# A change to a kernel

A Trainium2 kernel in raw Bass. Each change is traced through the code before it is run; then its result is given, and at the end why.

## The inputs

From the reference program:

~~~python
kernel_name = 'mk_seq_preln_d1_jaxref_r4_3ef11b'
_drawn_inputs = setup_inputs
def setup_inputs(seed: int=0):
    np.random.seed(seed)
    _w = jnp.asarray
    def _L0_attn_setup():
        import jax, jax.numpy as jnp
        import numpy as np
        HIDDEN = 1024
        NUM_HEADS = 32
        HEAD_DIM = HIDDEN // NUM_HEADS
        B, S = (2, 256)
        def _alibi_slopes(n):
            start = 2.0 ** (-2.0 ** (-(np.log2(n) - 3)))
            return np.array([start ** (i + 1) for i in range(n)], dtype=np.float32)
        key = jax.random.key(seed)
        k1, k2, k3, k4 = jax.random.split(key, 4)
        hidden_states = jax.random.normal(k1, (B, S, HIDDEN), jnp.float32)
        Wq = jax.random.normal(k2, (HIDDEN, HIDDEN), jnp.float32) * 0.02
        Wkv = jax.random.normal(k3, (HIDDEN, 2 * HEAD_DIM), jnp.float32) * 0.02
        Wo = jax.random.normal(k4, (HIDDEN, HIDDEN), jnp.float32) * 0.02
        return {'hidden_states': hidden_states, 'Wq': Wq, 'Wkv': Wkv, 'Wo': Wo}
    _L0_attn_in = _L0_attn_setup()
    def _L0_ffn_setup():
        import jax, jax.numpy as jnp
        import numpy as np
        IN_FEATURES = 1024
        def _dequantize(qweight, scale, zero_point):
            N, K_packed = qweight.shape
            groups = K_packed // 3
            p = qweight.reshape(N, groups, 3)
            v0 = p[:, :, 0] & 63
            v1 = p[:, :, 0] >> 6 & 63
            v2 = p[:, :, 1] & 63
            v3 = p[:, :, 2] & 63
            unpacked = jnp.stack([v0, v1, v2, v3], axis=2).reshape(N, groups * 4)
            unpacked = unpacked[:, :IN_FEATURES]
            return (unpacked.astype(jnp.float32) - zero_point) * scale
        key = jax.random.key(seed)
        k1, k2, k3, k4, k5 = jax.random.split(key, 5)
        x = jax.random.normal(k1, (8, 512, 1024), dtype=jnp.float32)
        qweight = jax.random.randint(k2, (1024, 768), 0, 1024, dtype=jnp.int32)
        weight_scale = jax.random.uniform(k3, (1024, 1), dtype=jnp.float32) * 0.02 + 0.001
        weight_zero_point = jax.random.uniform(k4, (1024, 1), dtype=jnp.float32) * 63.0
        bias = jax.random.normal(k5, (1024,), dtype=jnp.float32)
        return {'x': x, 'qweight': qweight, 'weight_scale': weight_scale, 'weight_zero_point': weight_zero_point, 'bias': bias}
    _L0_ffn_in = _L0_ffn_setup()
    _d = {'L0_attn_hidden_states': _L0_attn_in['hidden_states'], 'L0_attn_Wq': _L0_attn_in['Wq'], 'L0_attn_Wkv': _L0_attn_in['Wkv'], 'L0_attn_Wo': _L0_attn_in['Wo'], 'L0_ffn_qweight': _L0_ffn_in['qweight'], 'L0_ffn_weight_scale': _L0_ffn_in['weight_scale'], 'L0_ffn_weight_zero_point': _L0_ffn_in['weight_zero_point'], 'L0_ffn_bias': _L0_ffn_in['bias']}
    _x0 = _d['L0_attn_hidden_states']
    _d['L0_attn_hidden_states'] = jax.random.normal(jax.random.fold_in(jax.random.key(seed), 1), (4, 512, 1024), dtype=_x0.dtype)
    del _x0
    return _d
def setup_inputs(seed=0):
    import zlib
    import numpy as np
    out = dict(_drawn_inputs(seed))
    spreads = {}
    factors = {}
    for name, (base, spread) in spreads.items():
        noise = np.random.default_rng([zlib.crc32(name.encode()), seed]).standard_normal(out[name].shape)
        drawn = base * np.exp(spread * noise) if base else spread * noise
        out[name] = jnp.asarray(drawn.astype(out[name].dtype))
    for name, factor in factors.items():
        out[name] = (out[name] * factor).astype(out[name].dtype)
    return out
~~~

## The kernel

This version passes the check below. Parts that the changes do not touch are left out, as marked.

~~~python
from contextlib import ExitStack
import concourse.bass as bass
import numpy as np
from concourse import mybir
ALU = mybir.AluOpType
ACT = mybir.ActivationFunctionType
F32 = mybir.dt.float32
F32R = mybir.dt.float32r
BF16 = mybir.dt.bfloat16
I32 = mybir.dt.int32
P = 128
B, S, D = 4, 512, 1024
HEADS, HD = 32, 32
ROWS = B * S
CK = D // P
# ... lines 16 to 37 left out
def at_least(eng, sem, value):
    if value <= 0:
        return
    eng.wait_ge(sem, value)
def layer(nc, x, x_t, wq, wkv, wo, qweight_t, rows, kpos, slopes, out_t, qh_d, ql_d, ext_d, wi_d, inv_d, o_d, st_d):
    ctx = ExitStack()
    with ctx:
        def sem(name):
            return ctx.enter_context(nc.semaphore(name))
        def tensors(stack, side="left"):
            def sb(name, shape, dt=F32):
                return stack.enter_context(nc.sbuf_tensor(name, shape, dt, side=side))
            return sb
        sb = tensors(ctx)
# ... lines 52 to 55 left out
        sb = tensors(outer)
# ... lines 57 to 60 left out
        mh, ml = sb("mh", [16, 2, P], F32R), sb("ml", [16, 2, P], F32R)
        with ExitStack() as stage:
            junk = tensors(stage)("junk", [P, D])
        spill = sb("spill", [P, PT_COLS], BF16)
        sums = sb("sums", [P, S])
        with ExitStack() as stage:
            sb = tensors(stage)
            xt0 = sb("xt0", [P, 2 * CK, S], F32R)
            qst = [xt0[:, 4 * i:4 * i + 4, :] for i in range(4)]
            wqh, wql = sb("wqh", [P, CK, D], F32R), sb("wql", [P, CK, D], F32R)
            wkv2 = sb("wkv2", [P, CK, P], F32R)
            kv = sb("kv", [64, S])
            raw_kv = sb("raw_kv", [P, CK, 64])
            xs = sb("xs", [P, CK, S])
            xin = sb("xin", [P, 3, D])
            with ExitStack() as early:
                raw = tensors(early)("raw", [P, 2 * CK, S])
            xt1 = sb("xt1", [P, 2 * CK, S], F32R)
# ... lines 79 to 84 stand in the diff
            qh, ql = sb("qh", [P, 2, S], F32R), sb("ql", [P, 2, S], F32R)
            qw, qi = sb("qw", [P, D], I32), sb("qi", [P, D], I32)
            ssq = sb("ssq", [P, 4])
            turned_st = sb("turned_st", [2 * TPB, P])
            wt = sb("wt", [P, D], F32R)
        with ExitStack() as stage:
            sb = tensors(stage)
            sb("place_of_q", [P, 2 * CK, S])
            pt = [sb(f"pt{i}", [P, 4, PT_ROW]) for i in range(2)]
            o_st = sb("o_st", [P, S])
        sb = tensors(ctx, "right")
        sb("to_512_bytes", [P, 40])
        woh, wol = sb("woh", [P, CK, D], F32R), sb("wol", [P, CK, D], F32R)
        o_a = sb("o_a", [P, CK, 2, S], F32R)
        ob, inv_b = sb("ob", [P, 4, S]), sb("inv_b", [P, 2, S])
        pr = sb("pr", [P, 2, S], F32R)
        acc = sb("acc", [P, S])
        ysn = sb("ysn", [P, S])
        outer.close()
        sb = tensors(ctx)
# ... lines 105 to 130 left out
        xs_in = [sem(f"xs_in{c}") for c in range(CK)]
# ... lines 132 to 138 left out
        ln_stats, ln_aggr, ln_std, ln_rstd = (sem(n) for n in ("ln_stats", "ln_aggr", "ln_std", "ln_rstd"))
# ... lines 140 to 151 left out
        mx_clear = sem("mx_clear")
        s_done, max_done, mt_done, mh_done, ml_done = (sem(n) for n in ("s_done", "max_done", "mt_done", "mh_done", "ml_done"))
        st_done, exp_done, cut_done, add_done = sem("st_done"), sem("exp_done"), sem("cut_done"), sem("add_done")
        v_done, pv_done, o_taken, sums_taken, inv_done = (
            sem(n) for n in ("v_done", "pv_done", "o_taken", "sums_taken", "inv_done"))
        o_out, inv_out = sem("o_out"), sem("inv_out")
        wo_in = [sem(f"wo_in{i}") for i in range(4)]
        wo_hi, wo_lo = sem("wo_hi"), sem("wo_lo")
        rows_in, zs_done, share_done = sem("rows_in"), sem("zs_done"), sem("share_done")
        wi_in, wi_freed = [sem(f"wi_in{m}") for m in range(CK)], sem("wi_freed")
        x2_in = [[sem(f"x2_in{i}{h}") for h in range(2)] for i in range(2)]
        o_in = [sem(f"o_in{i}") for i in range(4)]
        inv_in = [sem(f"inv_in{i}") for i in range(2)]
        inv_1_in = [sem(f"inv_1_in{i}") for i in range(6)]
        o_norm, o_hi, o_lo = (sem(n) for n in ("o_norm", "o_hi", "o_lo"))
        tile_done, evicted = sem("tile_done"), sem("evicted")
        acc_done, pr_hi, pr_lo, summed = (sem(n) for n in ("acc_done", "pr_hi", "pr_lo", "summed"))
# ... lines 169 to 174 stand in the diff
        IN_ORDER = tuple(range(TPB)) + BY_ACT
        APART = {6: qi[:, :].bitcast(F32), 7: qw[:, :].bitcast(F32)}
        CENTRE = {4: (0, 1), 5: (2, 3), 6: (4, 5), 7: (6, 7)}
        TURN_M = (2, 3, 3)
        UNPACK = {2: 0, 6: 1}
        EARLY = {3: (4, 0, 4), 4: (0, 4, 8), 5: (0, 12, 8), 6: (0, 20, 8), 7: (0, 28, 4)}
        TURN_IN = ((5, 3), (4, 0), (4, 0))
        x_rows = x.rearrange("b s d -> (b s) d")
        xt_v = x_t.rearrange("b c p q -> b p c q")
        qw_v = qweight_t.rearrange("(a p j) n -> a j p n", a=2, j=3)
# ... lines 185 to 194 stand in the diff
        def xt(b, low):
            return (xt0 if b % 2 == 0 else xt1)[:, CK * low:CK * low + CK, :]
        def x_tile(T):
            return APART[T] if T in APART else xin[:, T % 3, :]
        def x_landed(T):
            if T in APART:
                return x_apart[T % 2], 16
            return x_in[T % 3], 16 * sum(i % 3 == T % 3 and i not in APART for i in range(T + 1))
        def bank(n):
            return n % 5 if n <= CK * LASTB else (n - CK * LASTB - 1) % 2
        def bank_before(n):
            return max((i for i in range(n) if bank(i) == bank(n)), default=-1)
        def qw_loads(e):
            return sum(i % 4 != 1 for i in range(e + 1))
        def scores_of(n):
            qb = n % 4
            return p_s[:, BANK[qb], BANK_AT[qb]:BANK_AT[qb] + (qb + 1) * P]
# ... lines 212 to 221 left out
        def tile_at(kind, t, m):
            return CK * PHASES.index((kind, t)) + m
# ... lines 224 to 229 left out
        def own_place(k):
            return {CK: 0, CK + 1: 1, CK + 2: 2, CK + 3: 3, CK + 6: 4, CK + 7: 5}.get(k)
# ... lines 232 to 251 left out
        def _(sp):
# ... lines 253 to 256 left out
            def load_x(T):
                before = max((i for i in range(T) if i % 3 == T % 3 and i not in APART), default=-1)
                if T not in APART and before in BY_ACT:
                    sp.wait_ge(sq_done, BY_ACT.index(before) + 1)
                elif T not in APART:
                    at_least(sp, ln_stats, 2 * before + 2)
                sp.dma_start(x_tile(T), x_rows[T * P:(T + 1) * P, :]).then_inc(x_landed(T)[0], 16)
            def load_xs(b, c):
                at_least(sp, x_lo, CK * (b - 1) + c + 1)
                sp.dma_start(xs[:, c, :], x_t[b, c]).then_inc(xs_in[c], 16)
# ... lines 267 to 278 left out
            def load_codes(e):
                if e % 4 != 1:
                    at_least(sp, unpacked, e)
                    sp.wait_ge(sq_done, BY_ACT.index(7) + 1)
                    sp.dma_start(qw[:, :], qw_v[e // 4, max(e % 4 - 1, 0)]).then_inc(qw_in, 16)
            def project(b):
                more = b < LASTB
                if more:
# ... lines 287 to 295 left out
                for m in range(CK):
                    if not more and m in (6, 7):
                        store_max(m - 6)
                    if not more and m in (2, 4, 6):
# ... lines 300 to 305 left out
                    if more and m == TURN_M[b] - 1:
                        store_stats(b + 1)
                    if more and m == TURN_M[b]:
# ... lines 309 to 312 left out
                    if m in UNPACK:
                        e = 2 * b + UNPACK[m]
                        sp.wait_ge(wt_done, e + 1)
                        sp.dma_start(wi_v[:, :, e, :], wt[:, :].bitcast(F32).rearrange("p (m n) -> p m n", m=CK)).then_inc(wt_out, 16)
                        if UNPACK[m] == 0:
# ... lines 318 to 385 left out
            def load_o(k):
# ... lines 387 to 392 left out
                elif 2 * CK <= k < 2 * CK + 4:
# ... lines 394 to 397 left out
            def load_inv(k):
                b, g = k // CK, k % CK
                sp.wait_ge(inv_out, 16 * (b + 1))
                if own_place(k) is not None:
                    sp.wait_ge(st_done, NU * (STEPS - 1 if own_place(k) < 4 else STEPS))
                elif 2 * CK <= k < 2 * CK + 2:
                    sp.wait_ge(o_lo, k - 3)
                else:
                    at_least(sp, o_norm, k - 5 if CK <= k < 2 * CK else k - 1)
                src = inv_d[b].rearrange("(j r) q -> j r q", j=4)[:, g:g + 1, :].to_broadcast([4, 32, S])
                sp.dma_start(inv_at(k), src).then_inc(inv_landed(k)[0], 16)
            def load_wi(m):
                if m < CK - 1:
                    sp.wait_ge(wi_freed, m + 1)
                else:
                    sp.wait_ge(tile_done, tile_at("o", 1, CK - 1) + 1)
                sp.dma_start(wi[:, m, :, :].bitcast(F32), wi_d[m]).then_inc(wi_in[m], 16)
            def store(t, m):
                sp.wait_ge(res_done, CK * t + m + 1)
# ... lines 417 to 422 stand in the diff
                load_x(T)
            for u in range(CK, 2 * CK):
                load_wq(u)
            for T in (6, 7, 3, 4, 5):
                load_x(T)
            for c in range(5):
                load_xs(1, c)
            store_stats(0)
            load_xs(1, 5)
            spread_stats(0)
            load_xs(1, 6)
            load_xs(1, 7)
            sp.dma_start(ext_d, slopes.rearrange("r h s -> r (h s)")).then_inc(ext_out, 16)
            for b in range(B):
                project(b)
            for s in range(STEPS):
                attend(s)
# ... lines 440 to 497 left out
        def _(pool):
# ... lines 499 to 503 left out
            def add(s, part):
                p = pt[s % 2]
                if part == 0:
                    pool.wait_ge(cut_done, 4 * s + 2)
                    pool.tensor_tensor(p[:, :, ADD_AT:ADD_AT + 3 * P], p[:, :, PT_AT[0] + P:PT_AT[0] + S],
                                       p[:, :, PT_AT[1]:PT_AT[1] + 3 * P], ALU.add).then_inc(add_done, 1)
                else:
# ... lines 511 to 513 left out
                    pool.tensor_tensor(to, to, p[:, :, PT_AT[2]:PT_AT[2] + 2 * P], ALU.add).then_inc(add_done, 1)
            def o_normal(k):
                pool.wait_ge(o_in[k % 4], 16 * (k // 4) + 16)
                pool.wait_ge(*inv_landed(k))
                pool.tensor_tensor(ob[:, k % 4, :], ob[:, k % 4, :], inv_at(k), ALU.mult).then_inc(o_norm, 1)
# ... lines 519 to 521 left out
            def add_x2(t, m):
                pool.wait_ge(evicted, tile_at("o", t, m) + 1)
                to = acc[:, :]
                if m == 1:
                    at_least(pool, pr_lo, 3 * (t - 1) + YSUM + 1 if t > 0 else 0)
                else:
                    pool.wait_ge(acc_done, 7 * t + m - 1)
                pool.tensor_tensor(to, x2_part(t, 0) if m == 1 else to, x2_part(t, m), ALU.add).then_inc(acc_done, 1)
            def add_square(t, m):
                k = CK * t + m
                pool.wait_ge(squared, k + 1)
                to = squares_of(t)
                if m > 1:
                    pool.wait_ge(sq_added, 7 * t + m - 1)
                elif t < LASTB:
                    at_least(pool, pre_done, CK * t)
                else:
                    pool.wait_ge(o_lo, CK * B)
                pool.tensor_tensor(to, xc_at(t, 0) if m == 1 else to, xc_at(t, m), ALU.add).then_inc(sq_added, 1)
            def y_low(m):
                k = CK * LASTB + m
# ... lines 543 to 549 stand in the diff
            pool.memset(pick[:, :], 1.0).then_inc(consts, 1)
            pool.memset(mask[:, :], ABOVE).then_inc(consts, 1)
            pool.memset(eps[:, :], EPS).then_inc(consts, 1)
            pool.wait_ge(consts, 5)
            pool.affine_select(out=ident[:, :], in_=ident[:, :], compare_op=ALU.not_equal, fill=1.0, base=0,
                               pattern=[[-1, P]], channel_multiplier=1).then_inc(consts, 1)
            own = mask[:, S - P:S]
            pool.affine_select(out=own, in_=own, compare_op=ALU.is_ge, fill=LOWEST, base=0,
                               pattern=[[-1, P]], channel_multiplier=1).then_inc(consts, 1)
            for at in (0, 8):
                pool.memset(pick[:, at:at + 7], 0.0).then_inc(consts, 1)
            pool.memset(mr[:, 0, 0:TPB], 0.0).then_inc(consts, 1)
            for m in mx:
                pool.memset(m[:, :], 0.0).then_inc(mx_clear, 1)
            pool.wait_ge(kv_in, 16)
            pool.wait_ge(kv_hi, 1)
            pool.tensor_tensor(wkv2[:, :, 64:P], raw_kv[:, :, :], wkv2[:, :, 0:64], ALU.subtract).then_inc(kv_lo, 1)
            for s in range(STEPS):
                cut(s, 0)
                cut(s, 1)
                add(s, 0)
                cut(s, 2)
                cut(s, 3)
                add(s, 1)
# ... lines 574 to 582 left out
                    if t == 1 and m > 4:
                        o_normal(2 * CK + m - 5)
                        o_low(2 * CK + m - 5)
                    if t == 2 and m > 3:
                        o_normal(3 * CK + m - 4)
                if t == 1:
                    for k in range(2 * CK + 3, 3 * CK):
                        o_normal(k)
                        o_low(k)
                if t == 2:
                    for k in range(3 * CK, 3 * CK + 4):
                        o_low(k)
                    for k in range(3 * CK + 4, 4 * CK):
                        o_normal(k)
                        o_low(k)
            for m in range(CK):
                y_low(m)
                if m in (2, 4, 6):
# ... lines 601 to 607 stand in the diff
            def mean():
                pe.wait_ge(consts, 9)
                pe.wait_ge(mx_clear, 2)
                for _ in range(6):
                    pe.matmul(p_mean[:, 0:P], share[:, :], mx[0][:, :], start=True, stop=True)
                for i in range(4):
                    pe.wait_ge(pair_done, i + 1)
                    last = pe.matmul(p_mean, share[:, :], pair[i], start=(i == 0), stop=(i == 3))
                last.then_inc(mean_done, 1)
            def turn_stats(b):
                pe.wait_ge(ln_rstd, TPB * (b + 1))
                at_least(pe, neg_mean, TPB * b)
                if b == 0:
                    pe.wait_ge(consts, 10)
                else:
                    pe.wait_ge(st_taken, b)
                if b == 1:
                    pe.wait_ge(x_mid, CK)
# ... lines 626 to 639 left out
            def queries(b, m, c, what):
                n, cols = CK * b + m, slice(m * P, (m + 1) * P)
                dst, wh, wl = p_q[bank(n)], wqh[:, c, cols], wql[:, c, cols]
                if what < 2:
                    if c == 0 and what == 0:
                        at_least(pe, q_freed, bank_before(n) + 1)
                    if b == 0:
                        pe.wait_ge((wq_hi, wq_lo)[what], WQ_ORDER.index(CK * (m // 4) + c) + 1)
# ... lines 648 to 706 left out
            def free_bank(s, at):
# ... lines 708 to 710 left out
                elif before >= 0:
                    k = before % RING
                    pe.wait_ge(exp_done, NU * (before // RING) + (k if k < TURN_AT else k - 1) + 1)
            def turn_max(s):
# ... lines 715 to 717 left out
                elif s == 1:
# ... lines 719 to 760 left out
            def attend(s):
                n, units, groups = 4 * (4 * s + AHEAD), 0, 0
                for what in ORDER:
# ... lines 764 to 768 left out
                    elif what == "x":
# ... lines 770 to 773 left out
                    elif what == "T":
# ... lines 775 to 790 left out
            def out_part(t, m, c):
# ... lines 792 to 803 left out
                elif (t, m) == (1, CK - 1):
# ... lines 805 to 884 left out
            for m in range(CK - 1):
                ffn_tile(LASTB, m)
                if m == 2:
                    over_features(LASTB, SQUARES)
            last_tile()
        @block.scalar
        def _(act):
            def std(T):
                act.wait_ge(ln_aggr, T + 1)
                act.activation(mv[:, T, 2:3], mv[:, T, 1:2], ACT.Sqrt, bias=eps[:, 0:1]).then_inc(ln_std, 1)
            def statistics(T):
                stat_mean(T)
                stat_deviation(T)
            def stat_mean(T):
                t, par = T % TPB, T // TPB % 2
                act.wait_ge(*x_landed(T))
                at_least(act, st_turned, T // TPB - 1)
# ... lines 902 to 911 stand in the diff
                               scale=1.0 / D).then_inc(ln_std, 1)
            def take_stats(b):
                act.wait_ge(st_turned, b + 1)
                at_least(act, st_out, 16 * b)
                act.copy(turned_st[:, :], turned_stats(b)).then_inc(st_taken, 1)
            def x_high(b, c):
                act.wait_ge(x_mid, CK * b + c + 1)
                if c == 0:
                    at_least(act, q_done, CK * (b - 1))
                act.copy(xt(b, 0)[:, c, :], xs[:, c, :]).then_inc(x_hi, 1)
            def wq_high(u):
                half, c = u // CK, u % CK
                act.wait_ge(raw_in[c], 16 * half + 16)
                act.copy(wqh[:, c, half * S:(half + 1) * S], raw[:, u, :]).then_inc(wq_hi, 1)
            def low_weights(b):
                act.wait_ge(kv_done, b + 1)
                at_least(act, kt_done, 4 * b)
                act.copy(kv[:, :], p_kv[64:P, :]).then_inc(kv_low, 1)
            def project(b):
                more = b < LASTB
# ... lines 932 to 934 left out
                for m in range(CK):
                    n = CK * b + m
                    if not more and m in (6, 7):
                        max_high(m - 6)
                    if not more and m == 5:
# ... lines 940 to 943 left out
                    if more and m == CK - 1:
                        for c in CENTRE[m]:
# ... lines 946 to 957 left out
                    if more and m < CK - 1:
                        for c in CENTRE.get(m, ()):
                            x_high(b + 1, c)
                    if m in UNPACK:
                        e = 2 * b + UNPACK[m]
# ... lines 963 to 1022 left out
            def pair_high(t, i):
# ... lines 1024 to 1026 left out
                elif i == YSUM:
# ... lines 1028 to 1031 left out
            def y_high(t, m):
# ... lines 1033 to 1035 left out
                elif m == 0 and t < LASTB:
                    act.wait_ge(tile_done, tile_at("f", t - 1, CK - 1) + 1)
                elif m == 0:
# ... lines 1039 to 1045 left out
            def deviation(t):
                act.wait_ge(summed, 3 * t + SQUARES + 1)
                if t == 0:
                    act.wait_ge(inv_out, 16 * B)
                else:
                    act.wait_ge(evicted, tile_at("f", t - 1, CK - 1) + 1)
                    act.wait_ge(ysn_done, t)
                act.activation(dev[:, :], p_var, ACT.Sqrt, bias=eps[:, 0:1]).then_inc(dev_done, 1)
            def chain(t):
                for m in range(0, CK, 2):
                    y_high(t, m)
                    y_high(t, m + 1)
                    if m == 2:
                        pair_high(t, YSUM)
                    square(t, m)
                    square(t, m + 1)
                pair_high(t, SQUARES)
                deviation(t)
# ... lines 1064 to 1070 stand in the diff
            act.dma_start(raw_kv[:, :, :], wkv.rearrange("p (c n) -> p c n", c=CK)).then_inc(kv_in, 16)
            act.dma_start(kt[R_BIAS:R_END, :], kpos).then_inc(kpos_in, 16)
            act.wait_ge(consts, 5)
            act.activation(mv[:, 0, 3:4], eps[:, 0:1], ACT.Sqrt).then_inc(table_in, 1)
            act.wait_ge(kv_in, 16)
            act.copy(wkv2[:, :, 0:64], raw_kv[:, :, :]).then_inc(kv_hi, 1)
            for c in range(CK):
                if c > 0:
                    x_high(0, c)
# ... lines 1080 to 1096 stand in the diff
            for b in range(B):
                project(b)
            for s in range(STEPS):
                attend(s)
            take_o(STEPS - 1)
            take_sums(B - 1)
            for k in range(CK, 2 * CK):
                o_high(k)
            act.wait_ge(max_done, 4 * HEADS_ALL)
            act.copy(share_r[:, :], share[:, :]).then_inc(share_done, 1)
            pair_high(0, MEAN)
            chain(0)
            for k in range(2 * CK, 3 * CK):
                if k == 2 * CK + 3:
                    pair_high(1, MEAN)
                o_high(k)
            chain(1)
            for k in range(3 * CK, 4 * CK):
                if k == 3 * CK + 2:
                    pair_high(2, MEAN)
                o_high(k)
# ... lines 1118 to 1124 stand in the diff
        @block.vector
        def _(dve):
            def moments(T):
                t, par = T % TPB, T // TPB % 2
                dve.wait_ge(*x_landed(T))
                for i in range(2):
                    dve.bn_stats(stats[:, T % 2, i, :], xin[:, T % 3, i * S:(i + 1) * S]).then_inc(ln_stats, 1)
                dve.wait_ge(ln_stats, 2 * T + 2)
                dve.bn_aggr(mv[:, T, 0:2], stats[:, T % 2, :, :].rearrange("p a b -> p (a b)")).then_inc(ln_aggr, 1)
            def rstd(T):
                t, par, n = T % TPB, T // TPB % 2, IN_ORDER.index(T)
                at_least(dve, st_turned, T // TPB - 1)
                dve.wait_ge(ln_std, n + 1)
                dve.reciprocal(mr[:, par, TPB + t:TPB + t + 1], mv[:, n % 4, 2:3]).then_inc(ln_rstd, 1)
            def centre(b, c):
                dve.wait_ge(xs_in[c], 16 * (b + 1))
                if b == 0:
                    dve.wait_ge(mean_done, 1)
                else:
                    dve.wait_ge(mean_in, 16 * b)
                dve.tensor_tensor(xs[:, c, :], xs[:, c, :], p_mean if b == 0 else mean_b[:, :],
                                  ALU.subtract if b == 0 else ALU.add).then_inc(x_mid, 1)
# ... lines 1147 to 1151 left out
            def wq_low(u):
                half, c = u // CK, u % CK
                dve.wait_ge(wq_hi, WQ_ORDER.index(u) + 1)
                at = (slice(None), c, slice(half * S, (half + 1) * S))
                dve.tensor_tensor(wql[at], raw[:, u, :], wqh[at], ALU.subtract).then_inc(wq_lo, 1)
            def unpack(e):
                dve.wait_ge(qw_in, 16 * qw_loads(e))
                at_least(dve, wt_done, e)
                dve.wait_ge(sq_done, BY_ACT.index(6) + 1)
                if e % 4 == 1:
                    dve.tensor_scalar(qi[:, :], qw[:, :], 6, 63, ALU.logical_shift_right, ALU.bitwise_and).then_inc(unpacked, 1)
                else:
                    dve.tensor_scalar(qi[:, :], qw[:, :], 63, None, ALU.bitwise_and).then_inc(unpacked, 1)
            def keys_values(b):
                cols = slice(b * S, (b + 1) * S)
                dve.wait_ge(kv_low, b + 1)
                dve.tensor_tensor(kv[:, :], kv[:, :], p_kv[0:64, :], ALU.add).then_inc(kv_sum, 1)
# ... lines 1169 to 1173 left out
                for r in (0, 32, 64):
                    dve.scalar_tensor_tensor(out=kt[r:r + 32, :], in0=kv[0:32, :], scalar=SCALE, in1=rstd_b[0:32, b % 2, :],
                                             op0=ALU.mult, op1=ALU.mult).then_inc(kt_done, 1)
                dve.tensor_tensor(kt[96:P, :], kv[32:64, :], rstd_b[32:64, b % 2, :], ALU.mult).then_inc(kt_done, 1)
                dve.wait_ge(kt_done, 4 * b + 3)
                dve.tensor_copy(kst[0:96, cols], kt[0:96, :]).then_inc(k_done, 1)
                dve.wait_ge(k_done, 2 * b + 1)
                dve.tensor_tensor(kst[64:96, cols], kt[64:96, :], kst[64:96, cols], ALU.subtract).then_inc(k_done, 1)
            def scaled_q(n):
                b, m = n // CK, n % CK
                dve.wait_ge(q_done, n + 1)
                dve.wait_ge(rstd_in, 16 * (b + 1))
                at_least(dve, ql_done, n - 1)
                dve.tensor_tensor(qt[:, m % 2, :], p_q[bank(n)], rstd_b[:, b % 2, :], ALU.mult).then_inc(q_freed, 1)
            def q_low(n):
                b, m = n // CK, n % CK
                dve.wait_ge(qh_done, n + 1)
                at_least(dve, q_out[m % 2], 32 * (n // 2))
                dve.tensor_tensor(ql[:, m % 2, :], qt[:, m % 2, :], qh[:, m % 2, :], ALU.subtract).then_inc(ql_done, 1)
            def project(b):
# ... lines 1194 to 1201 stand in the diff
                            if m == 6 and i == 2:
                                max_low(0)
                    if not more and m == 7:
                        max_low(1)
                    if more and m == CK - 1:
                        for c in CENTRE[m]:
                            centre(b + 1, c)
# ... lines 1209 to 1220 stand in the diff
                    if m == (3 if b == 0 else 1):
# ... lines 1222 to 1228 stand in the diff
                s, j, qb = n // 16, n // 4 % 4, n % 4
                if n == 0:
                    dve.wait_ge(mx_clear, 2)
                if n % 16 == 0:
                    at_least(dve, mt_done, s - 1)
                at_least(dve, max_done, n - 3)
                if qb != 1:
                    dve.wait_ge(s_done, n + 2 if qb == 0 else n + 1)
                keys = (qb + 1) * P
                dve.tensor_tensor_reduce(spill[:, SPILL_AT[qb]:SPILL_AT[qb] + keys], scores_of(n),
                                         mask[:, S - keys:S], 1.0, LOWEST, ALU.add, ALU.max,
                                         mx[s % 2][:, n % 16:n % 16 + 1]).then_inc(max_done, 1)
            def max_low(s):
                dve.wait_ge(mh_done, s + 1)
                at_least(dve, m_in[s % 2], 32 * (s // 2))
                dve.scalar_tensor_tensor(out=ml[:, s % 2, :], in0=turned_max(s)[0:16, :], scalar=-1.0, in1=mh[:, s % 2, :],
                                         op0=ALU.mult, op1=ALU.subtract).then_inc(ml_done, 1)
            def invert(b, part):
                dve.wait_ge(sums_taken, 2 * b + 2)
                of = slice(part * 32, part * 32 + 32)
                dve.reciprocal(sums[:, of], sums[:, of]).then_inc(inv_done, 1)
            def wo_low(h):
                dve.wait_ge(wo_hi, h + 1)
                dve.tensor_tensor(wo_half(wol, h), wo_half(ob, h), wo_half(woh, h), ALU.subtract).then_inc(wo_lo, 1)
            def attend(s):
                first = 4 * (4 * s + AHEAD)
# ... lines 1255 to 1261 stand in the diff
                    if i == 3 and 0 < s < STEPS - 1:
                        max_low(s + 1)
                    if i % 4 == 1 and s > GROUPS and s % GROUPS in (2, 3, 4, 5):
                        invert(s // GROUPS - 1, 4 * (s % GROUPS - 2) + i // 4)
                    if i == 9 and 0 <= s - 3 < HALVES:
                        wo_low(s - 3)
                    if i == 9 and s in (20, 22, 24, 26, 28):
                        o_normal((s - 20) // 2)
                    if i == 9 and s in (21, 23, 25, 27, 29):
                        o_low((s - 21) // 2)
                    if s == STEPS - 2 and i == 4:
                        o_normal(6)
                        o_low(5)
                        o_low(6)
                        o_normal(7)
                    if s == STEPS - 1 and i == 0:
                        o_low(7)
                        for k in range(CK, CK + 6):
                            o_normal(k)
            def o_normal(k):
                dve.wait_ge(o_in[k % 4], 16 * (k // 4) + 16)
                dve.wait_ge(*inv_landed(k))
                dve.tensor_tensor(o_normal_at(k), ob[:, k % 4, :], inv_at(k), ALU.mult).then_inc(o_norm, 1)
# ... lines 1285 to 1287 left out
            def evict_o(t, m):
# ... lines 1289 to 1291 left out
                dve.tensor_tensor(x2_part(t, m), x2_part(t, m), ring[u % 5], ALU.add).then_inc(evicted, 1)
# ... lines 1293 to 1296 left out
            def centre2(t, m):
# ... lines 1298 to 1301 left out
                elif t == LASTB and m < 6:
                    dve.wait_ge(o_lo, CK * B)
                elif t == LASTB:
                    dve.wait_ge(sq_added, 7 * t + max(m - 6, 1))
                elif k >= 3:
# ... lines 1307 to 1317 left out
            def sum_centred(t):
                dve.scalar_tensor_tensor(out=acc[:, :], in0=p_mean2, scalar=-float(CK), in1=acc[:, :],
                                         op0=ALU.mult, op1=ALU.add).then_inc(ys_raw, 1)
# ... lines 1321 to 1323 left out
                if i == 0:
                    sum_centred(t)
                if i == 1:
                    pair_low(t, YSUM)
                if t < LASTB:
                    y_low(t, 2 * i)
                    y_low(t, 2 * i + 1)
            def rstd2(t, half):
                dve.wait_ge(dev_done, t + 1)
                of = slice(half * S // 2, (half + 1) * S // 2)
                dve.reciprocal(dev[:, of], dev[:, of]).then_inc(rstd_done, 1)
            def sum_normal(t):
                dve.wait_ge(rstd_done, 2 * t + 2)
                dve.wait_ge(summed, 3 * t + YSUM + 1)
                if t == LASTB:
                    dve.wait_ge(pre_done, CK * t)
                dve.tensor_tensor(ysn[:, :], p_ysum, dev[:, :], ALU.mult).then_inc(ysn_done, 1)
# ... lines 1341 to 1347 stand in the diff
                at_least(dve, res_done, k - 1)
                if t == 2 and m < 2:
                    dve.wait_ge(o_lo, CK * B)
                dve.wait_ge(tile_done, u + 1)
                dve.scalar_tensor_tensor(out=scaled_at(t, m), in0=ring[u % 5], scalar=scal[:, m:m + 1], in1=dev[:, :],
                                         op0=ALU.mult, op1=ALU.mult).then_inc(evicted, 1)
            def finish(h):
                t, m = LASTB, CK - 1
# ... lines 1356 to 1362 stand in the diff
                dve.wait_ge(evicted, u + h + 1)
                dve.scalar_tensor_tensor(out=x2_part(t, m)[:, of], in0=scaled_at(t, m)[:, of],
# ... lines 1365 to 1371 stand in the diff
            for i in range(4):
                for c in (2 * i, 2 * i + 1):
                    dve.wait_ge(xs_in[c], 16)
                dve.tensor_tensor(pair[i], xs[:, 2 * i, :], xs[:, 2 * i + 1, :], ALU.add).then_inc(pair_done, 1)
            dve.wait_ge(mean_done, 1)
            dve.tensor_tensor(xt(0, 0)[:, 0, :], xs[:, 0, :], p_mean, ALU.subtract).then_inc(x_hi, 1)
            centre(0, 0)
# ... lines 1379 to 1393 stand in the diff
            for i in range(B):
                dve.tensor_copy(kst[R_BIAS:R_END, i * S:(i + 1) * S], kt[R_BIAS:R_END, :]).then_inc(kst_ext, 1)
            for b in range(B):
                project(b)
            for s in range(STEPS):
                attend(s)
            for m in range(3):
                evict_o(0, m)
            o_normal(CK + 6)
            o_normal(CK + 7)
            for m in range(3, CK):
                for k in (CK + 2 * m - 6, CK + 2 * m - 5):
                    if k < 2 * CK:
                        o_low(k)
                evict_o(0, m)
                if m < CK - 1:
                    for part in range(4):
                        invert(LASTB, 4 * (m - 3) + part)
            pair_low(0, MEAN)
            for t in (1, 2, 3):
# ... lines 1414 to 1422 left out
                if t == 1:
                    dve.wait_ge(rows_in, 16)
                    dve.scalar_tensor_tensor(out=zs[:, :], in0=scal[:, CK:2 * CK], scalar=-1.0, in1=scal[:, 0:CK],
                                             op0=ALU.mult, op1=ALU.mult).then_inc(zs_done, 1)
                    dve.wait_ge(zs_done, 1)
                sum_normal(t - 1)
                offset(t - 1, 0)
                pair_low(t, MEAN)
                offset(t - 1, 1)
                for m in range(CK):
                    evict_f(t - 1, m)
                    result(t - 1, m)
                    if t == LASTB and m < 4:
                        chain(t, m)
                    if (t, m) == (LASTB, 7):
                        pair_low(LASTB, SQUARES)
                    if m + 2 < CK:
                        offset(t - 1, m + 2)
# ... lines 1441 to 1446 stand in the diff
            for h in range(2):
                finish(h)
def build(nc, x, x_t, wq, wkv, wo, qweight_t, rows, kpos, slopes, out_t):
    qh_d = nc.dram_tensor("qh_d", [B, CK, P, S], F32, kind="Internal").ap()
    ql_d = nc.dram_tensor("ql_d", [B, CK, P, S], F32, kind="Internal").ap()
    ext_d = nc.dram_tensor("ext_d", [2, HEADS * S], F32, kind="Internal").ap()
    wi_d = nc.dram_tensor("wi_d", [CK, P, CK, P], F32, kind="Internal").ap()
    inv_d = nc.dram_tensor("inv_d", [B, P, S], F32, kind="Internal").ap()
    o_d = nc.dram_tensor("o_d", [B, CK, P, S], F32, kind="Internal").ap()
    st_d = nc.dram_tensor("st_d", [B, 2 * S], F32, kind="Internal").ap()
    layer(nc, x, x_t, wq, wkv, wo, qweight_t, rows, kpos, slopes, out_t, qh_d, ql_d, ext_d, wi_d, inv_d, o_d, st_d)
def feature_order():
    return np.array([S * (c // 4) + 4 * p + c % 4 for c in range(CK) for p in range(P)])
def slope_table():
    start = 2.0 ** (-2.0 ** (-(np.log2(HEADS) - 3)))
    slopes = np.array([start ** (i + 1) for i in range(HEADS)], dtype=np.float32)
    high = (slopes.view(np.uint32) & np.uint32(0xFFFFF000)).view(np.float32)
# ... lines 1464 to 1494 left out
~~~

## The check

Each version is built for the chip and then run in the instruction-level simulator with its race detector on. The run must end, and the outputs must be finite and agree with the reference within bounds. A version can fail by a data race, a semaphore race, a deadlock, NaN or inf, wrong values, a read of memory that it has not written, or a refusal by the build. The simulator fills memory that was never written with NaN and refuses most reads of bytes that still belong to an earlier tile. The race detector takes semaphore waits and drains, with what follows from them, as order. Queue order serves between TensorE's matmuls and transposes, except in the row-tile case below; on another engine it does not order a compute instruction's write after an earlier compute instruction's read, whatever the distance. It also counts as data races, when nothing orders them, two engines on one PSUM bank and 32-partition quadrant, reads included; two matmuls from different row tiles of one tiling mode into one bank and quadrant; and two Pool instructions in which different Q7 cores both read or both write the same 16 partitions, the cores being counted from each operand's start partition. A wait on an engine's compute instruction covers its earlier compute instructions. Most reads of SBUF or PSUM bytes last written under another tensor's name are refused, padding included.

## Change 1, to the kernel above

~~~diff
--- before.py
+++ after.py
@@ -79,6 +79,7 @@
             stats = sb("stats", [P, 2, 2, 6])
             mv = sb("mv", [P, 4, 4])
             mr = sb("mr", [P, 2, 2 * TPB])
+            sb("to_512_bytes_2", [P, 72])
             mean_b, rstd_b = sb("mean_b", [P, S]), sb("rstd_b", [P, 2, S])
             kt = sb("kt", [P, S])
             qt = sb("qt", [P, 2, S])
@@ -169,6 +170,7 @@
         centred, y_hi, y_lo, squared, sq_added = (sem(n) for n in ("centred", "y_hi", "y_lo", "squared", "sq_added"))
         ys_raw, dev_done, rstd_done, ysn_done = (sem(n) for n in ("ys_raw", "dev_done", "rstd_done", "ysn_done"))
         offset_done, pre_done, res_done = sem("offset_done"), sem("pre_done"), sem("res_done")
+        first_pre = sem("first_pre")
         stored = [[sem(f"stored{i}{h}") for h in range(2)] for i in range(2)]
         LASTB = B - 1
         BY_ACT = (6, 7, 4, 5) + tuple(range(2 * TPB, TILES))
@@ -185,10 +187,11 @@
         st_v = st_d.rearrange("b (i p) -> b i p", p=P)
         wi_v = wi_d.rearrange("m p e n -> p m e n")
         pair = (qt[:, 0, :], qt[:, 1, :], mean_b[:, :], rstd_b[:, 0, :])
-        LATER = {5: (8,), 6: (9,), 7: (10,)}
-        WQ_ORDER = [u for c in range(CK) for u in (c,) + LATER.get(c, ())] + [11, 12, 13, 14, 15]
+        LATER = {6: (8,), 7: (9,)}
+        WQ_ORDER = [u for c in range(CK) for u in (c,) + LATER.get(c, ())] + [10, 11, 12, 13, 14, 15]
         PHASES = (("o", 0), ("o", 1), ("f", 0), ("o", 2), ("f", 1), ("o", 3), ("f", 2), ("f", 3))
         MEAN, YSUM, SQUARES = range(3)
+        OWN = 2
         SPILL_AT = (0, P, 3 * P, 6 * P)
         BANK, BANK_AT = (0, 0, 1, 2), (0, P, 0, 0)
         BANK_LAST = (1, 1, 2, 3)
@@ -417,6 +420,7 @@
                 sp.dma_start(out_t[t, m], x2_part(t, m)).then_inc(stored[t % 2][m // 4], 16)
             for c in range(0, CK, 2):
                 load_xs(0, c)
+            sp.wait_ge(xs_in[3], 16)
             for u in range(CK):
                 load_wq(u)
             for T in range(3):
@@ -543,7 +547,7 @@
                 pool.wait_ge(y_hi, k + 1)
                 pool.tensor_tensor(y_part(LASTB, m, 1), xc_at(LASTB, m), y_part(LASTB, m, 0), ALU.subtract).then_inc(y_lo, 1)
             def add_offset(t, m):
-                pool.wait_ge(offset_done, m + 1)
+                pool.wait_ge(offset_done, m - OWN + 1)
                 pool.tensor_tensor(x2_part(t, m), x2_part(t, m), xc[:, m % 3, :], ALU.add).then_inc(pre_done, 1)
             pool.memset(ident[:, :], 0.0).then_inc(consts, 1)
             pool.memset(share[:, :], 1.0 / D).then_inc(consts, 1)
@@ -601,7 +605,7 @@
                     add_square(LASTB, m // 2)
             for m in range(4, CK):
                 add_square(LASTB, m)
-            for m in range(CK):
+            for m in range(OWN, CK):
                 add_offset(LASTB, m)
         @block.tensor
         def _(pe):
@@ -902,10 +906,15 @@
                 act.activation(junk[:, :], x_tile(T), ACT.Copy, scale=-1.0 / D,
                                accum_out=mr[:, par, t:t + 1]).then_inc(neg_mean, 1)
             def stat_deviation(T):
+                stat_squares(T)
+                stat_root(T)
+            def stat_squares(T):
                 t, par, n = T % TPB, T // TPB % 2, BY_ACT.index(T)
                 act.wait_ge(neg_mean, n + 1)
                 act.activation(junk[:, :], x_tile(T), ACT.Square, bias=mr[:, par, t:t + 1],
                                accum_out=ssq[:, n % 4:n % 4 + 1]).then_inc(sq_done, 1)
+            def stat_root(T):
+                n = BY_ACT.index(T)
                 act.wait_ge(sq_done, n + 1)
                 at_least(act, ln_rstd, n + 1)
                 act.activation(mv[:, n % 4, 2:3], ssq[:, n % 4:n % 4 + 1], ACT.Sqrt, bias=eps[:, 0:1],
@@ -1064,7 +1073,7 @@
             def offset(t, m):
                 act.wait_ge(ysn_done, t + 1)
                 act.wait_ge(sq_added, 7 * t + 7)
-                at_least(act, pre_done, CK * t + m - 2)
+                at_least(act, pre_done, CK * t + m - OWN - 2)
                 act.activation(xc[:, m % 3, :], ysn[:, :], ACT.Copy, scale=zs[:, m:m + 1]).then_inc(offset_done, 1)
             for c in range(1, CK, 2):
                 act.dma_start(xs[:, c, :], x_t[0, c]).then_inc(xs_in[c], 16)
@@ -1080,17 +1089,19 @@
                 wq_high(c)
                 if c == 5:
                     stat_mean(6)
+                if c == 5:
+                    stat_squares(6)
                 if c in (2, 3, 4, 5):
                     std(c - 2)
                 if c == 5:
-                    stat_deviation(6)
+                    stat_root(6)
                 if c == 6:
                     take_stats(0)
                 for u in LATER.get(c, ()):
                     wq_high(u)
                 if c == 6:
                     stat_mean(7)
-            for u in range(11, 2 * CK):
+            for u in range(10, 2 * CK):
                 wq_high(u)
             stat_deviation(7)
             statistics(4)
@@ -1118,7 +1129,7 @@
             chain(2)
             pair_high(3, MEAN)
             chain(3)
-            for m in range(CK):
+            for m in range(OWN, CK):
                 offset(LASTB, m)
             act.wait_ge(res_done, CK * B + 1)
             act.dma_start(out_t[LASTB, CK - 1][:, S // 2:S], x2_part(LASTB, CK - 1)[:, S // 2:S]).then_inc(stored[1][1], 16)
@@ -1194,8 +1205,6 @@
                 more = b < LASTB
                 for m in range(CK):
                     n = CK * b + m
-                    if m in UNPACK:
-                        unpack(2 * b + UNPACK[m])
                     if not more and m in EARLY:
                         for i in range(EARLY[m][2]):
                             maximum(EARLY[m][1] + i)
@@ -1209,12 +1218,17 @@
                             x_low(b + 1, c - 1)
                         x_low(b + 1, CK - 1)
                     scaled_q(n)
-                    if n < CK * B - 1:
-                        q_low(n)
+                    ahead = more and m < CK - 1 and m in CENTRE and m not in UNPACK
                     if b == 0 and m == 1:
                         rstd(7)
                         rstd(4)
                         rstd(5)
+                    elif m in UNPACK:
+                        unpack(2 * b + UNPACK[m])
+                    elif ahead:
+                        centre(b + 1, CENTRE[m][0])
+                    if n < CK * B - 1:
+                        q_low(n)
                     if 0 < b < LASTB and m in (0, 1):
                         for t in (2 * m, 2 * m + 1):
                             rstd(4 * b + 4 + t)
@@ -1222,7 +1236,8 @@
                         keys_values(b)
                     if more and m < CK - 1:
                         for c in CENTRE.get(m, ()):
-                            centre(b + 1, c)
+                            if not (ahead and c == CENTRE[m][0]):
+                                centre(b + 1, c)
                             if c > 0:
                                 x_low(b + 1, c - 1)
             def maximum(n):
@@ -1255,7 +1270,7 @@
                 for i in range(16):
                     if first + i < 4 * HEADS_ALL:
                         maximum(first + i)
-                    if s == 0 and i == 3:
+                    if s == 0 and i == 11:
                         q_low(CK * B - 1)
                     if s == STEPS - 2 and i == 0:
                         o_normal(5)
@@ -1341,7 +1356,7 @@
             def offset(t, m):
                 dve.wait_ge(ysn_done, t + 1)
                 dve.scalar_tensor_tensor(out=x2_part(t, m), in0=ysn[:, :], scalar=zs[:, m:m + 1], in1=x2_part(t, m),
-                                         op0=ALU.mult, op1=ALU.add).then_inc(pre_done, 1)
+                                         op0=ALU.mult, op1=ALU.add).then_inc(first_pre if t == LASTB else pre_done, 1)
             def evict_f(t, m):
                 u, k = tile_at("f", t, m), CK * t + m
                 dve.wait_ge(rstd_done, 2 * t + 2)
@@ -1356,7 +1371,7 @@
                 u, k, of = tile_at("f", t, m), CK * t + m, slice(h * S // 2, (h + 1) * S // 2)
                 if h == 0:
                     dve.wait_ge(res_done, k - 1)
-                    dve.wait_ge(pre_done, k + 1)
+                    dve.wait_ge(pre_done, k - OWN + 1)
                 dve.wait_ge(tile_done, u + h + 1)
                 dve.scalar_tensor_tensor(out=scaled_at(t, m)[:, of], in0=ring[(u + h) % 5][:, of], scalar=scal[:, m:m + 1],
                                          in1=dev[:, of], op0=ALU.mult, op1=ALU.mult).then_inc(evicted, 1)
@@ -1365,7 +1380,12 @@
                                          scalar=scal[:, 2 * CK + m:2 * CK + m + 1], in1=x2_part(t, m)[:, of],
                                          op0=ALU.add, op1=ALU.add).then_inc(res_done, 1)
             def result(t, m):
-                dve.wait_ge(pre_done, CK * t + m + 1)
+                if t < LASTB:
+                    dve.wait_ge(pre_done, CK * t + m + 1)
+                elif m < OWN:
+                    dve.wait_ge(first_pre, m + 1)
+                else:
+                    dve.wait_ge(pre_done, CK * t + m - OWN + 1)
                 dve.wait_ge(evicted, tile_at("f", t, m) + 1)
                 dve.scalar_tensor_tensor(out=x2_part(t, m), in0=scaled_at(t, m), scalar=scal[:, 2 * CK + m:2 * CK + m + 1],
                                          in1=x2_part(t, m), op0=ALU.add, op1=ALU.add).then_inc(res_done, 1)
@@ -1379,15 +1399,17 @@
             for c in range(CK):
                 wq_low(c)
                 x_low(0, c)
+                if c == 5:
+                    moments(3)
                 if c + 1 < CK:
                     centre(0, c + 1)
                 if c in (2, 3, 4, 5):
                     rstd(c - 2)
-                if c in (1, 2, 3, 4):
+                if c in (1, 2, 3):
                     moments(c - 1)
                 for u in LATER.get(c, ()):
                     wq_low(u)
-            for u in range(11, 2 * CK):
+            for u in range(10, 2 * CK):
                 wq_low(u)
             rstd(6)
             dve.wait_ge(kpos_in, 16)
@@ -1441,6 +1463,8 @@
             rstd2(LASTB, 0)
             rstd2(LASTB, 1)
             sum_normal(LASTB)
+            for m in range(OWN):
+                offset(LASTB, m)
             for m in range(CK - 1):
                 evict_f(LASTB, m)
                 result(LASTB, m)
~~~

### Trace

1. The hunks in diff order.
- Pad `to_512_bytes_2` [P, 72] after `mr`; `mean_b` through `wt` move up 288 bytes.
- New semaphore `first_pre`.
- `LATER`, `WQ_ORDER`, and `OWN = 2`.
- SP waits `xs_in[3]` before `load_wq`.
- Pool `add_offset` wait, and its loop starts at OWN.
- ACT `stat_deviation` split in two.
- ACT `offset` wait on `pre_done`.
- ACT startup order; ACT offset loop starts at OWN.
- DVE `project`: `unpack`, `rstd(7,4,5)` and one `centre` move between `scaled_q` and `q_low`.
- `q_low(31)` goes from i=3 to i=11 in `attend(0)`.
- DVE `offset` increments `first_pre` for LASTB; `finish` and `result` waits change.
- DVE startup: `moments(3)` at c=5, `range(10)`.
- DVE runs `offset(3,0)` and `offset(3,1)`.

2. Pad. `stats` has 24 floats, `mv` 16, `mr` 16: 56 floats, 224 bytes. With 288 that is 512. The pad is never accessed. The total cannot be formed because lines 52-60 are left out; growth is 288 bytes. Nothing reads a shifted tensor under another name. Overlap with the right-side tensors existed before; its guards are mostly left out.

3. SP wait. `xs_in[3]` gets its first 16 from `act.dma_start(xs[:, c, :], x_t[0, c])`, at the head of ACT with no wait in front. The second increment comes from `load_xs(1, 3)`, later on SP itself. Only one DMA can meet 16, and no cycle forms.

4. `WQ_ORDER` is now 0..6, 8, 7, 9, 10..15. ACT issues `wq_high` 0..5, 6, then 8, then 7, 9, and `range(10, 16)`. DVE `wq_low` goes the same way and waits `WQ_ORDER.index(u) + 1`, and PE indexes the same list. All sixteen appear once. Unit 8 is now produced after ACT's `take_stats(0)`, which needs PE's `turn_stats(0)`. Could PE ask for unit 8 before it turns the statistics? PE's startup order is in the left-out lines; this cannot be closed from print.

5. Startup at c=5. ACT: `x_high(0,5)`, `wq_high(5)`, `stat_mean(6)`, `stat_squares(6)` (neg_mean 1), then `std(3)` needing `ln_aggr` 4. DVE: `wq_low(5)` and `x_low(0,5)` need only ACT work before `std(3)`; then `moments(3)`, `centre(0,6)`, `rstd(3)`. SP's `load_x(3)` waits `ln_stats` 2, `load_x(4)` 4, `load_x(5)` 6; none needs 8. No cycle in the printed lines.
`moments(3)` rewrites `stats[:, 1]`, read by `bn_aggr` of tile 1, and queue order does not protect that. `rstd(2)` at c=4 waited `ln_std` 3, which follows `ln_aggr` 3, so the read is finished. For `moments(2)`, `rstd(1)` at c=3 is in front in the same way.

6. The split. `ln_std` order stays std 0..3, then root(6) as the fifth; `rstd(6)` has index 4 and waits 5. `stat_root(6)` waits `sq_done` 1 and `ln_rstd` 1 before it rewrites `mv[:, 0, 2:3]`. `stat_mean(7)` writes `junk` after the `sq_done` wait. These agree.

7. `project`, b=0, m=1. DVE now waits `ln_std` 8 (tile 5) before `q_low(1)`. Tile 5's ACT work is in a left-out part of ACT's `project`. In the passing order `rstd(5)` preceded `scaled_q(2)`, so that work cannot stand behind ACT's take of q(2), which needs `q_freed` 3. It may stand behind the take of q(1), which needs `q_freed` 2, and `scaled_q(1)` still comes first. Nothing before it on ACT is shown to need `ql_done` 2.

8. `unpack`. m=2 and m=6 each reach the `elif`, since `b == 0 and m == 1` excludes neither; e runs 0..7. Its waits `qw_in`, `wt_done` and `sq_done` are kept. ACT's conversion may stand before or after its take of q(n): `unpack` comes after `scaled_q` and before `q_low`, so either order proceeds. At b=3, m=6 it now follows maxima 20..27 and `scaled_q(30)`. SP blocks on `wt_done` 8 there, with `store_max(0)` and the m in (2,4,6) branch already issued. No printed score input stands behind that wait.

9. `centre`. `ahead` holds for m=4 and 5. m=4: centre 0, `q_low`, centre 1, `x_low` 0. m=5: centre 2, `q_low`, `x_low` 1, centre 3, `x_low` 2. `x_mid` counts keep channel order. Can `centre(b+1, 0)` before `q_low` close a cycle? It needs `mean_in`, from SP's spread at m=2 or 3, which needs PE's turn at (5,3) or (4,0). For n=5, `bank_before` is 0, so `q_freed` 1 suffices. ACT's `x_high(b+1, ...)` must already stand behind its take of q(n), or the old order would have hung. That take needs `scaled_q`, not `q_low(n)`. `qt` is safe: `scaled_q(n)` waits `ql_done` n-1, and `q_low(n)` waits `qh_done`.

10. `q_low(31)` at i=11. EARLY sums to 32, so the first maximum in `attend(0)` is 32 if AHEAD is 8. The delayed call now follows maxima 36..43 as well. A hang would need PE's scores for those to depend on something SP issues behind its wait for ql 31. Maxima 32..35 already had to finish first, and they belong to the same step of four heads. Per-head loads or PE units placed between would matter, and those lines are left out. `qt` and `ql` have no new printed writer in that stretch.

11. Last block. ACT offset m=2..7 raises `offset_done` to m-1; Pool waits `m - OWN + 1`, equal to m-1. Pool raises `pre_done` to 25 for m=2 and to 30 for m=7. ACT slot reuse: m=5 waits 24+5-2-2 = 25, which is `add_offset(2)` on slot 2; m=7 waits 27, which is `add_offset(4)` on slot 1. `result(3,2)` waits 25, `result(3,6)` 29, `finish` 31-2+1 = 30. `first_pre` has one incrementer and waits 1 and 2. Pool's increments follow DVE's 24, because `sum_normal(3)` waits `pre_done` 24 before `ysn_done` 4. The printed consumers `add_square` and `sum_normal` use at most 24.

12. DVE `offset(3,0)`. It reads `ysn` behind `ysn_done` 4 and `zs` behind `zs_done`; `x2_part(3,0)` was written by `evict_o`, covered by later `evicted` waits in `result(2, m)`. The write after `centre2`'s read on the same queue needs a wait: `ysn_done` 4 comes from `sum_normal`, issued later than `centre2`, and a wait covers earlier instructions. Pool's `add_x2` read precedes the in-place `acc` update by `sum_centred`; the `acc_done` wait is left out. All operands are fp32 SBUF, with a [P,1] scalar as the Trainium skill's VectorE page allows. `result(3,0)` waits `first_pre` 1 before reading. `sq_added` 28 still covers Pool's reads of `xc` before ACT writes it.

13. Weighing. All counts agree. What remains is a hang through unseen PE or SP order (steps 4 and 10), and after that the space total. The riskiest new access is the DVE write of `x2_part(3, m)`, closed by `dve.wait_ge(ysn_done, t + 1)`. The forecast is a pass.

Verdict before the run: it passes the check (chance of passing: 81 in 100).

### Result

The version passed the check. It also gave the right result on a Trainium2 chip.

## Why change 1 passed

A near version failed with a data race:

~~~text
RaceCondition: Single-core race (core 0)
WRITE(mv) without proper synchronization with prior op READ(mv) which is DVE instruction #40, but this WRITE is only synchronized with DVE instructions through #38.
Prior Instruction I-8736 : DVE Reciprocal wait:S[ln_std]>=4 out=[dt.float32@mr_set+7:[[16, 128], [1, 1]]] in=[dt.float32@mv_set+14:[[16, 128], [1, 1]]]  update:S[ln_rstd]++1
Current Instruction I-7091 : ACT Activation wait:S[ln_aggr]>=4 out=[dt.float32@mv_set+14:[[16, 128], [1, 1]]] in=[dt.float32@mv_set+13:[[16, 128], [1, 1]], dt.float32@eps_set:[[1, 128], [1, 1]], 1, 0] func=ActivationFunctionType.Sqrt  update:S[ln_std]++1
~~~

From that version to this one:

~~~diff
--- before.py
+++ after.py
@@ -907,8 +907,13 @@
                                accum_out=mr[:, par, t:t + 1]).then_inc(neg_mean, 1)
             def stat_deviation(T):
+                stat_squares(T)
+                stat_root(T)
+            def stat_squares(T):
                 t, par, n = T % TPB, T // TPB % 2, BY_ACT.index(T)
                 act.wait_ge(neg_mean, n + 1)
                 act.activation(junk[:, :], x_tile(T), ACT.Square, bias=mr[:, par, t:t + 1],
                                accum_out=ssq[:, n % 4:n % 4 + 1]).then_inc(sq_done, 1)
+            def stat_root(T):
+                n = BY_ACT.index(T)
                 act.wait_ge(sq_done, n + 1)
                 at_least(act, ln_rstd, n + 1)
@@ -1086,7 +1091,9 @@
                     stat_mean(6)
                 if c == 5:
-                    stat_deviation(6)
+                    stat_squares(6)
                 if c in (2, 3, 4, 5):
                     std(c - 2)
+                if c == 5:
+                    stat_root(6)
                 if c == 6:
                     take_stats(0)
~~~

`ln_std` is one counter raised by both `std(T)` and the square root of the tiles that ACT handles, and `rstd(T)` picks its value by place: `dve.wait_ge(ln_std, n + 1)` with `n = IN_ORDER.index(T)`, where the order is 0, 1, 2, 3, 6, 7, 4, 5. ACT must therefore raise it in that order. Here `stat_squares(6)` stands in front of `std(3)`, but `stat_root(6)` stands behind it. The fourth increment is `std(3)`'s and the fifth is tile 6's; `rstd(3)` waits 4 and `rstd(6)` waits 5.

In the near version the whole `stat_deviation(6)` came before `std(3)`, so tile 6's root was the fourth increment. The message shows the result: `DVE Reciprocal wait:S[ln_std]>=4` reads `mv_set+14`, which is `mv[:, 3, 2:3]`, and writes `mr_set+7`, tile 3's place. The ACT Sqrt with `wait:S[ln_aggr]>=4` writes the same `mv_set+14`; this is `std(3)`. The reader could pass on tile 6's increment, so nothing ordered that write with the read.

The positional order comes from the code, the missing order from the message. By the code, `rstd(3)` in the near version could read `mv[:, 3, 2:3]` before `std(3)`, its first writer, has written it; no chip run of that version is shown.

The trace in hindsight. The forecast was right. Step 6 decided it: it recounts "std 0..3, then root(6) as the fifth" and `rstd(6)` waiting 5, which is exactly the order the near version broke, though it does not spell out that an earlier root would release `rstd(3)`. 

Steps 4, 7, 9 and 10 rested partly on left-out PE, SP and ACT lines, step 12 on a left-out `acc_done` wait, and step 2 on a total that could not be formed. The pass settles the hang doubts, the space doubt and that ordering for the checker. The chip run shows a right result there too. Step 13 named the `x2_part` write as the riskiest access; the near version's run points to `mv` instead.

To carry over. When an increment is moved on a semaphore whose waits are counted by position in a list, recount which instruction gives each value, and check that every waiter's value still belongs to the producer of the bytes it reads.
